# Feed-forward stage: hidden-state transposes moved from TensorE to transposing DMAs, with deeper buffers, fixed PSUM banks and re-indexed waits

A Trainium2 kernel in raw Bass, reviewed for correctness before it was run.

## The reference

~~~python
import numpy as np
import jax
import jax.numpy as jnp
def _softmax(x, axis=-1):
    return jax.nn.softmax(x, axis=axis)
def _gelu(x):
    return jax.nn.gelu(x, approximate=True)
def _silu(x):
    return jax.nn.silu(x)
def _sigmoid(x):
    return jax.nn.sigmoid(x)
def _layernorm(x, axis=-1, eps=1e-05):
    m = jnp.mean(x, axis=axis, keepdims=True)
    v = jnp.var(x, axis=axis, keepdims=True)
    return (x - m) / jnp.sqrt(v + eps)
def _scatter_add(tgt, idx, src, axis=0):
    return tgt.at[idx].add(src)
def _segment_sum(src, seg, n):
    return jax.ops.segment_sum(src, seg, n)
kernel_name = 'mk_flamingo_gated_d1_seqx_r4_6e78ff'
def setup_inputs(seed: int=0):
    np.random.seed(seed)
    _w = jnp.asarray
    def _rec_inputs():
        import jax
        import jax.numpy as jnp
        _rk = jax.random.key(seed)
        x = 7.22e-05 + 1 * jax.random.normal(jax.random.fold_in(_rk, 1), (16, 256, 512), jnp.float32)
        _lenS = 256 - jax.random.randint(jax.random.fold_in(_rk, 7), (16,), 0, max(1, 256 // 4) + 1, jnp.int32)
        _lenS2 = 256 - jax.random.randint(jax.random.fold_in(_rk, 8), (16,), 0, max(1, 256 // 4) + 1, jnp.int32)
        _ctx_512P = jax.random.normal(jax.random.fold_in(_rk, 11), (16, 16, 128), jnp.float32)
        _ctx_512c = jax.random.dirichlet(jax.random.fold_in(_rk, 511), 0.3 * jnp.ones((16,), jnp.float32), (16, 256))
        _ctx_512t = jnp.einsum('bsk,bkd->bsd', _ctx_512c, _ctx_512P)
        _ctx_512t = _ctx_512t * jax.lax.rsqrt(jnp.mean(jnp.square(_ctx_512t)) + 1e-12) * 0.953939
        ctx_512 = -0.000514642 + 1.00011 * (_ctx_512t + 0.3 * jax.random.normal(jax.random.fold_in(_rk, 611), (16, 256, 128), jnp.float32))
        _g = jax.random.normal(jax.random.fold_in(_rk, 9001), (2, 1), jnp.float32)
        _g = jnp.sign(_g) * jnp.maximum(jnp.abs(_g), 1.0) + (_g == 0) * 1.0
        g_xattn = _g[0]
        g_ffn = _g[1]
        return (x, ctx_512, g_xattn, g_ffn)
    x, ctx_512, g_xattn, g_ffn = _rec_inputs()
    def _L0_xattn_setup():
        import jax, jax.numpy as jnp
        import numpy as np
        B, S, H, NH, L = (2, 512, 512, 16, 128)
        HD = H // NH
        key = jax.random.key(seed)
        k1, k2, k3, k4, k5 = jax.random.split(key, 5)
        scale = 0.02
        return {'q': jax.random.normal(k1, (B, S, H), dtype=jnp.float32), 'latent_kv': jax.random.normal(k2, (B, S, L), dtype=jnp.float32), 'Wq': jax.random.normal(k3, (H, H), dtype=jnp.float32) * scale, 'Wkv_expand': jax.random.normal(k4, (2 * H, L), dtype=jnp.float32) * scale, 'Wout': jax.random.normal(k5, (H, H), dtype=jnp.float32) * scale}
    _L0_xattn_all = _L0_xattn_setup()
    _L0_xattn_in = {k: v for k, v in _L0_xattn_all.items() if k in ('Wq', 'Wkv_expand', 'Wout')}
    del _L0_xattn_all
    def _L0_ffn_setup():
        import jax, jax.numpy as jnp
        import numpy as np
        QMAX = 127.0
        EPS = 1e-08
        def _quant_dequant(v, axis):
            scale = jnp.max(jnp.abs(v), axis=axis, keepdims=True) / QMAX
            scale = jnp.maximum(scale, EPS)
            q = jnp.clip(jnp.round(v / scale), -QMAX, QMAX)
            return q * scale
        def _ste(v, axis):
            return v + jax.lax.stop_gradient(_quant_dequant(v, axis) - v)
        key = jax.random.key(seed)
        k1, k2, k3 = jax.random.split(key, 3)
        H, I = (512, 1408)
        x = jax.random.normal(k1, (4, 512, H), dtype=jnp.float32)
        w_gate_up = jax.random.normal(k2, (2 * I, H), dtype=jnp.float32) * H ** (-0.5)
        w_down = jax.random.normal(k3, (H, I), dtype=jnp.float32) * I ** (-0.5)
        return {'x': x, 'w_gate_up': w_gate_up, 'w_down': w_down}
    _L0_ffn_all = _L0_ffn_setup()
    _L0_ffn_in = {k: v for k, v in _L0_ffn_all.items() if k in ('w_gate_up', 'w_down')}
    del _L0_ffn_all
    return {'x': x, 'ctx_512': ctx_512, 'g_xattn': g_xattn, 'g_ffn': g_ffn, 'L0_xattn_Wq': _L0_xattn_in['Wq'], 'L0_xattn_Wkv_expand': _L0_xattn_in['Wkv_expand'], 'L0_xattn_Wout': _L0_xattn_in['Wout'], 'L0_ffn_w_gate_up': _L0_ffn_in['w_gate_up'], 'L0_ffn_w_down': _L0_ffn_in['w_down']}
def reference(x, ctx_512, g_xattn, g_ffn, L0_xattn_Wq, L0_xattn_Wkv_expand, L0_xattn_Wout, L0_ffn_w_gate_up, L0_ffn_w_down):
    import jax
    import jax.numpy as jnp
    def _L0_xattn_ref(q, latent_kv, Wq, Wkv_expand, Wout):
        import jax, jax.numpy as jnp
        import numpy as np
        B, S, H, NH, L = (2, 512, 512, 16, 128)
        HD = H // NH
        b, sq, _ = q.shape
        sk = latent_kv.shape[1]
        qp = q @ Wq.T
        kv = latent_kv @ Wkv_expand.T
        k, v = jnp.split(kv, 2, axis=-1)
        qh = qp.reshape(b, sq, NH, HD).transpose(0, 2, 1, 3)
        kh = k.reshape(b, sk, NH, HD).transpose(0, 2, 1, 3)
        vh = v.reshape(b, sk, NH, HD).transpose(0, 2, 1, 3)
        inv_sqrt_d = 1.0 / jnp.sqrt(jnp.float32(HD))
        scores = jnp.einsum('bhqd,bhkd->bhqk', qh, kh) * inv_sqrt_d
        causal = jnp.tril(jnp.ones((sq, sk), dtype=bool))
        scores = jnp.where(causal, scores, jnp.finfo(scores.dtype).min)
        attn = jax.nn.softmax(scores, axis=-1)
        out = jnp.einsum('bhqk,bhkd->bhqd', attn, vh)
        out = out.transpose(0, 2, 1, 3).reshape(b, sq, H)
        return out @ Wout.T
    def _L0_ffn_ref(x, w_gate_up, w_down):
        import jax, jax.numpy as jnp
        import numpy as np
        QMAX = 127.0
        EPS = 1e-08
        def _quant_dequant(v, axis):
            scale = jnp.max(jnp.abs(v), axis=axis, keepdims=True) / QMAX
            scale = jnp.maximum(scale, EPS)
            q = jnp.clip(jnp.round(v / scale), -QMAX, QMAX)
            return q * scale
        def _ste(v, axis):
            return v + jax.lax.stop_gradient(_quant_dequant(v, axis) - v)
        I = w_down.shape[1]
        xq = _ste(x, axis=-1)
        w1q = _ste(w_gate_up, axis=-1)
        gate_up = jnp.einsum('bsh,oh->bso', xq, w1q)
        gate, up = (gate_up[..., :I], gate_up[..., I:])
        h = jax.nn.silu(gate) * up
        hq = _ste(h, axis=-1)
        w2q = _ste(w_down, axis=-1)
        return jnp.einsum('bsi,oi->bso', hq, w2q)
    x = x + jnp.tanh(g_xattn[0]) * _L0_xattn_ref(_layernorm(x, axis=-1), ctx_512, L0_xattn_Wq, L0_xattn_Wkv_expand, L0_xattn_Wout)
    x = x + jnp.tanh(g_ffn[0]) * _L0_ffn_ref(_layernorm(x, axis=-1), L0_ffn_w_gate_up, L0_ffn_w_down)
    return x
_drawn_inputs = setup_inputs
def setup_inputs(seed=0):
    import zlib
    import numpy as np
    out = dict(_drawn_inputs(seed))
    spreads = {}
    factors = {'L0_xattn_Wq': 17.048}
    for name, (base, spread) in spreads.items():
        noise = np.random.default_rng([zlib.crc32(name.encode()), seed]).standard_normal(out[name].shape)
        drawn = base * np.exp(spread * noise) if base else spread * noise
        out[name] = jnp.asarray(drawn.astype(out[name].dtype))
    for name, factor in factors.items():
        out[name] = (out[name] * factor).astype(out[name].dtype)
    return out
~~~

## The kernel before

This version passed the check below.

Parts that the change does not touch are left out, as marked.

~~~python
from contextlib import ExitStack
import concourse.bass as bass
from concourse import mybir
F32 = mybir.dt.float32
F32R = mybir.dt.float32r
BF16 = mybir.dt.bfloat16
ALU = mybir.AluOpType
ACT = mybir.ActivationFunctionType
AX = mybir.AxisListType
P = 128
HD = 32
BLOCKS = 4
DMA = 16
ROUND = 12582912.0
QMAX = 127.0
QEPS = 1e-8
LNEPS = 1e-5
MASKED = -1e37
LOWEST = -3e38
def wait_for(eng, sem, count):
    if isinstance(count, int) and count <= 0:
        return
    eng.wait_ge(sem, count)
def stand_alone(eng, passed):
    eng.sem_inc(passed, 1)
def gated_block(nc, x, ctxT, g_xattn, g_ffn, WqT, WkvT, WoT, w1, w2, out):
    B, S, H = x.shape
    L = ctxT.shape[0]
    I = w2.shape[1]
    ST = S // P
    KH = H // P
    NHEAD = H // HD
    GROUPS = NHEAD // BLOCKS
    PAIRS = NHEAD // 2
    CAUSAL = S + P
    NT = B * ST
    W1T = 2 * I // P
    IT = I // P
    SCALE = float(HD) ** -0.5
    assert L == P and ST == 2 and KH == 4 and GROUPS == 4 and 2 * H <= 1024
    CHUNKS = [(0, 512), (512, 512), (1024, I - 1024)]
    HALVES = [(0, 6), (6, IT - 6)]
    MOVES = 3 * BLOCKS
    x1_scratch = nc.dram_tensor("x1_scratch", (NT, P, H), F32, kind="Internal").ap()
    xq_scratch = nc.dram_tensor("xq_scratch", (NT, P, H), BF16, kind="Internal").ap()
    w1_scratch = nc.dram_tensor("w1_scratch", (P, KH, 2 * I), BF16, kind="Internal").ap()
    w2_scratch = nc.dram_tensor("w2_scratch", (P, IT, H), BF16, kind="Internal").ap()
    with ExitStack() as top:
        def place(stack):
            return lambda name, shape, dt: stack.enter_context(nc.sbuf_tensor(name, shape, dt))
        def sem(name):
            return top.enter_context(nc.semaphore(name))
        keep = place(top)
        psum = top.enter_context(nc.psum_tensor("psum", [P, 8, 512], F32))
        def bank16(k):
            return psum[:, k, :].bitcast(BF16)
        passed = {n: sem(n + "_passed") for n in ("sp", "pool", "dve")}
# ... lines 58 to 69 left out
        NW = W1T + KH
        DIAGS, EARLY = 20, 8
# ... lines 72 to 135 left out
        nb2 = inA("nb2", [P, ST], F32)
        am2 = inA("am2", [P, ST], F32)
        sx2 = inA("sx2", [P, ST], F32)
        ri2 = inA("ri2", [P, ST], F32)
        wq_raw = v[:].rearrange("p a t h -> p (a t) h")
        flat = prob[:].rearrange("p a b k h q -> p (a b k h q)")
        wo_raw = flat[:, 0:KH * H].rearrange("p (k h) -> p k h", k=KH)
        wkv_raw = flat[:, KH * H:(KH + 2) * H]
        spread_f = u[:].rearrange("p g c -> p (g c)")[:, 0:GROUPS * P]
        names = """wq_in wkv_in wo_in g_in const sel table split high gate w_loaded w_max w_step w_inv w_kept w_mag
            w_int w_done w_copied w_stored x_loaded c_loaded xres_loaded q_moved k_moved m_moved x1_stored xq_stored
            ones_set t_done q_done k_done v_done s_done mt_done st_done pv_done sums_done bc_done o_done xt_done
            t_hi o_hi q_hi k_hi mt_copied v_copied exp_done u_copied xn2_done xh_done
            t_lo t_copied k_copied max_done nm_hi nm_lo on_done o_lo q_lo k_lo x1_done xt_copied rec_done rec_hi rec_split
            st1 mv1 ve1 ve2 st2 mv2 am2 sx2 sxk ri2
            c_hi c_split sel_done rs1 nb1 rs2 nb2 xm_done xq_done""".split()
        s = {n: sem("a_" + n) for n in names}
        f = {n: sem("f_" + n) for n in """w1_loaded w2_loaded diag bc steps x_loaded0 x_loaded1 x_loaded2 x_loaded3
            x1_loaded0 x1_loaded1 gu_done ht_done d_done silu_done hm_done ht_copied xs a_done c_done hmax hstep hrec
            hinv y_done prod_done hq_done out_done stored0 stored1""".split()}
        def load_x(sp, tile, r):
            sp.dma_start(xqb[:, r].rearrange("p k c -> p (k c)"), xq_scratch[tile]).then_inc(f[f"x_loaded{r}"], DMA)
        def present(batch):
            return not isinstance(batch, int) or 0 <= batch < B
        PIECES = KH + W1T // 2
        w1_rows = w1.rearrange("(m t p) h -> m p t h", t=2, p=P)
        w1_cols = w1_scratch.rearrange("p k (m t c) -> m p t k c", t=2, c=P)
        def is_piece(i):
            return not isinstance(i, int) or 0 <= i < PIECES
        def of_w2(i):
            return isinstance(i, int) and i < KH
        def halves(i):
            return HALVES if of_w2(i) else [(0, KH), (KH, KH)]
        WORK = [("K", 0, 1), ("K", 1, 1), ("Q", 0, 1), ("BC", 0, -1), ("BC", 1, -1), ("Q", 1, 1), ("V", 0, 1),
                ("XT", 0, -2), ("O", 0, -1), ("O", 1, -1), ("V", 1, 1), ("XT", 1, -2), ("T", 0, 2), ("T", 1, 2),
                ("W", 0, 1), ("W", 1, 1)]
        FREED = {"T": "t_copied", "BC": "on_done", "Q": "q_lo", "K": "k_copied", "O": "x1_done", "V": "v_copied",
                 "XT": "xt_copied", "W": "w_copied"}
        BANK = {w[:2]: 6 + i % 2 for i, w in enumerate(WORK)}
        def work_bank(pe, b, what, t):
            i = [w[:2] for w in WORK].index((what, t))
            at, slot = i, b
            while True:
# ... lines 179 to 184 left out
                if is_piece(slot + d) if w == "W" else present(slot + d):
                    wait_for(pe, s[FREED[w]], 2 * (slot + d) + k + 1)
                    break
            return BANK[what, t]
        def run_slots(eng, slot):
            for b in range(-3, B + 2):
                slot(b, b % 2, b // 2)
# ... lines 192 to 195 left out
        with nc.Block() as block:
            @block.sync
            def _(sp):
# ... lines 199 to 206 left out
                def load_piece(i):
                    if of_w2(i):
                        sp.dma_start(wrow[:], w2[i * P:(i + 1) * P, :]).then_inc(s["w_loaded"], DMA)
                    else:
                        sp.dma_start(wrow[:, 0:2 * H].rearrange("p (t h) -> p t h", t=2), w1_rows[i - KH]).then_inc(s["w_loaded"], DMA)
                sp.dma_start(xln[:], x_tok[0]).then_inc(s["x_loaded"], DMA)
                sp.dma_start(wkv_raw, WkvT).then_inc(s["wkv_in"], DMA)
                sp.dma_start(craw[:], c_bat[0]).then_inc(s["c_loaded"], DMA)
# ... lines 215 to 218 left out
                load_piece(0)
                def slot(b, par, turn):
                    nb, tb = b + 1, b - 1
                    if isinstance(b, int) and b == B:
                        sp.wait_ge(s["st_done"], PAIRS * B)
                        sp.wait_ge(s["w_stored"], 2 * DMA * PIECES)
                        sp.dma_start(w1q[:], w1_scratch).then_inc(f["w1_loaded"], DMA)
                        sp.dma_start(w2q[:], w2_scratch).then_inc(f["w2_loaded"], DMA)
                        sp.wait_ge(s["xq_stored"], DMA * (B - 2))
                        for tile in range(2):
# ... lines 229 to 255 left out
                    if present(b + 3) and not (isinstance(b, int) and b == -3):
                        sp.wait_ge(s["t_done"], 2 * (b + 3))
                        stand_alone(sp, passed["sp"])
                        sp.dma_start(xln[:], x_tok[b + 3]).then_inc(s["x_loaded"], DMA)
                    if is_piece(b + 1):
                        for k, (j0, nj) in enumerate(halves(b + 1)):
# ... lines 262 to 265 left out
                            else:
                                dst = w1_cols[b + 1 - KH][:, k]
                            sp.dma_start(dst, wintT[:, j0:j0 + nj, :]).then_inc(s["w_stored"], DMA)
                run_slots(sp, slot)
                sp.wait_ge(s["x1_stored"], DMA * B)
            @block.gpsimd
            def _(pool):
# ... lines 273 to 299 left out
                def rsqrt(mv, ve, rs, nb, n, batch):
                    pool.wait_ge(s["mv" + n], 2 * batch + 2)
                    stand_alone(pool, passed["pool"])
                    pool.tensor_scalar(ve[:], mv[:, :, 1], 1.0, LNEPS, ALU.mult, ALU.add).then_inc(s["ve" + n], 1)
                    pool.tensor_scalar(nb[:], mv[:, :, 0], -1.0, 0.0, ALU.mult, ALU.add).then_inc(s["ve" + n], 1)
                    pool.wait_ge(s["ve" + n], 2 * batch + 2)
                    pool.tensor_tensor(rs[:], ve[:], neg_half[:], ALU.pow).then_inc(s["rs" + n], 1)
                    pool.wait_ge(s["rs" + n], batch + 1)
                    pool.tensor_tensor(nb[:], nb[:], rs[:], ALU.mult).then_inc(s["nb" + n], 1)
                def slot(b, par, turn):
                    tb = b - 1
                    def select(pair):
# ... lines 312 to 324 left out
                    def quantise(t):
                        if present(tb):
                            pool.wait_ge(s["ri2"], 2 * tb + t + 1)
                            stand_alone(pool, passed["pool"])
                            pool.tensor_scalar(xn2[:, t, :], xn2[:, t, :], ri2[:, t:t + 1], ROUND,
                                               ALU.mult, ALU.add).then_inc(s["xm_done"], 1)
                            pool.wait_ge(s["xm_done"], 2 * tb + t + 1)
                            wait_for(pool, s["xt_done"], 2 * tb)
                            stand_alone(pool, passed["pool"])
                            pool.tensor_scalar(xq[:, t, :], xn2[:, t, :], 1.0, -ROUND,
                                               ALU.mult, ALU.add).then_inc(s["xq_done"], 1)
                    def split_context():
                        if present(b + 2):
                            pool.wait_ge(s["c_loaded"], DMA * (b + 3))
                            wait_for(pool, s["v_done"], 2 * (b + 2))
                            stand_alone(pool, passed["pool"])
                            pool.tensor_scalar(c_hi[:], craw[:], 1.0, 0.0, ALU.mult, ALU.add).then_inc(s["c_hi"], 1)
                            pool.wait_ge(s["c_hi"], b + 3)
                            pool.tensor_tensor(c_lo[:], craw[:], c_hi[:].bitcast(F32), ALU.subtract).then_inc(s["c_split"], 1)
# ... lines 344 to 360 left out
                    if is_piece(b + 1):
# ... lines 362 to 364 left out
                        stand_alone(pool, passed["pool"])
                        pool.tensor_scalar(wint[:, 0:n], wrow[:, 0:n], 1.0, -ROUND, ALU.mult, ALU.add).then_inc(s["w_int"], 1)
                    if present(b + 2):
                        wait_for(pool, s["xh_done"], 2 * (b + 2))
# ... lines 369 to 388 left out
            def _(act):
                def high_weights(name, hi, raw):
                    act.wait_ge(s[name + "_in"], DMA)
                    act.activation(hi[:], raw, ACT.Copy).then_inc(s["high"], 1)
                high_weights("wkv", wkv_hi, wkv_raw)
                def keep_steps(first, last):
                    for m in range(first, last):
# ... lines 396 to 398 left out
                        if n0 < n2:
                            act.activation(s1[:, n0 * P:n2 * P], psum[:, m % 4, 0:(n2 - n0) * P],
                                           ACT.Copy).then_inc(f["steps"], 1)
                        n2 = max(n0, n2)
                        if n2 < n1:
                            act.activation(s2[:, (n2 - W1T) * P:(n1 - W1T) * P], psum[:, m % 4, (n2 - n0) * P:(n1 - n0) * P],
                                           ACT.Identity, scale=gates[:, 1:2]).then_inc(f["steps"], 1)
                def slot(b, par, turn):
                    nb, tb = b + 1, b - 1
                    if isinstance(b, int) and b == -1:
# ... lines 409 to 413 left out
                    def high_q(m):
                        if present(nb):
                            act.wait_ge(s["q_done"], 2 * nb + m + 1)
                            wait_for(act, s["q_moved"], DMA * MOVES * nb)
                            act.activation(q_hi[:, 2 * m:2 * m + 2, :],
                                           psum[:, BANK["Q", m], :].rearrange("p (g c) -> p g c", c=S), ACT.Copy).then_inc(s["q_hi"], 1)
                    if present(nb):
                        for m in range(2):
                            bank = psum[:, BANK["K", m], :].rearrange("p (g c) -> p g c", c=S)
                            act.wait_ge(s["k_done"], 2 * nb + m + 1)
                            wait_for(act, s["k_moved"], DMA * MOVES * nb)
                            act.activation(k_hi[:, 2 * m:2 * m + 2, :], bank, ACT.Copy).then_inc(s["k_hi"], 1)
                            wait_for(act, s["k_lo"], 2 * nb)
                            act.wait_ge(s["t_lo"], 2 * (nb + 1))
                            act.activation(both[:, 2 * m:2 * m + 2, :], bank, ACT.Copy).then_inc(s["k_copied"], 1)
                    if isinstance(b, int) and b == -1:
                        act.wait_ge(s["g_in"], 2 * DMA)
                        act.activation(gates[:], graw[:], ACT.Tanh).then_inc(s["gate"], 1)
                    def copy_v(t):
                        if present(nb):
                            act.wait_ge(s["v_done"], 2 * nb + t + 1)
                            wait_for(act, s["pv_done"], GROUPS * (nb - 1))
                            if isinstance(nb, int) and nb == 0:
                                act.wait_ge(s["split"], 2)
                            act.activation(v[:, 1 - par, t, :], psum[:, BANK["V", t], :], ACT.Copy).then_inc(s["v_copied"], 1)
                    high_q(0)
                    if present(tb):
                        for k in range(2):
                            act.wait_ge(s["on_done"], 2 * tb + k + 1)
                            wait_for(act, s["o_done"], 2 * tb)
                            act.activation(o_hi[:, 2 * k:2 * k + 2, :], u[:, 2 * k:2 * k + 2, :], ACT.Copy).then_inc(s["o_hi"], 1)
                    if isinstance(b, int) and b == B:
                        keep_steps(0, EARLY // 4)
# ... lines 447 to 454 left out
                    if present(b):
                        act.wait_ge(s["mt_done"], b + 1)
                        wait_for(act, s["m_moved"], 2 * DMA * b)
                        act.activation(nmT[:], psum[0:2 * NHEAD, 0, 0:S], ACT.Copy).then_inc(s["mt_copied"], 1)
                        act.wait_ge(s["mt_copied"], b + 1)
                        wait_for(act, s["st_done"], PAIRS * (b - 1))
# ... lines 461 to 463 left out
                    def norm1(t):
                        if present(b + 2):
                            act.wait_ge(s["nb1"], b + 3)
                            act.activation(xln[:, t, :], xln[:, t, :], ACT.Identity, scale=rs1[:, t:t + 1],
                                           bias=nb1[:, t:t + 1]).then_inc(s["xh_done"], 1)
                    def high_t(t):
                        if present(b + 2):
# ... lines 471 to 522 left out
            def _(dve):
# ... lines 524 to 529 left out
                def slot(b, par, turn):
# ... lines 531 to 555 left out
                    def normalise(k):
                        if present(tb):
                            dve.wait_ge(s["bc_done"], 2 * tb + k + 1)
                            dve.wait_ge(s["u_copied"], GROUPS * tb + 2 * k + 2)
                            uu = u[:, 2 * k:2 * k + 2, :].rearrange("p g c -> p (g c)")
                            dve.tensor_tensor(uu, psum[:, BANK["BC", k], :], uu, ALU.mult).then_inc(s["on_done"], 1)
                    if present(tb):
                        dve.wait_ge(s["sums_done"], b)
# ... lines 564 to 569 left out
                        dve.scalar_tensor_tensor(out=rec2[:], in0=rec_hi[:].bitcast(F32), scalar=lo_rows[:, 0:1],
                                                 in1=rec[:], op0=ALU.mult, op1=ALU.add).then_inc(s["rec_split"], 1)
                    maxima(0, 4)
                    normalise(0)
# ... lines 574 to 579 left out
                    if present(b):
                        dve.wait_ge(s["max_done"], 2 * NHEAD * (b + 1))
                        wait_for(dve, s["mt_done"], b)
                        dve.tensor_scalar(nm[:, :, 0, :], mx[:, par, :, :], -1.0, None, ALU.mult).then_inc(s["nm_hi"], 1)
                        dve.wait_ge(s["nm_hi"], b + 1)
                        dve.scalar_tensor_tensor(out=nm[:, :, 1, :], in0=mx[:, par, :, :], scalar=-1.0,
                                                 in1=nm[:, :, 0, :].bitcast(F32), op0=ALU.mult,
                                                 op1=ALU.subtract).then_inc(s["nm_lo"], 1)
                    def copy_xq(t):
                        if present(b - 2):
                            dve.wait_ge(s["xt_done"], 2 * (b - 2) + t + 1)
                            wait_for(dve, s["xq_stored"], DMA * (b - 2))
                            dve.tensor_copy(xqT[:, t, :, :].rearrange("p k c -> p (k c)"),
                                            bank16(BANK["XT", t])[:, 0:H]).then_inc(s["xt_copied"], 1)
                    copy_xq(0)
                    if isinstance(b, int) and b == B:
                        dve.wait_ge(s["st_done"], PAIRS * B)
                        for n in range(NW):
                            if n >= DIAGS:
                                dve.wait_ge(f["bc"], n - DIAGS + 1)
                            dve.tensor_scalar(diag[:, n % DIAGS, :], ident[:], w_scale[:, n:n + 1], None,
                                              ALU.mult).then_inc(f["diag"], 1)
                    if present(b + 2):
                        dve.wait_ge(s["x_loaded"], DMA * (b + 3))
                        for t in range(ST):
                            dve.bn_stats(st1[:, t, :], xln[:, t, :]).then_inc(s["st1"], 1)
# ... lines 606 to 609 left out
                    if isinstance(b, int) and b == -1:
                        low_weights(2, wo_hi, wo_lo, wo_raw)
                        dve.wait_ge(s["sel"], 6)
                        dve.tensor_copy(spread[:].rearrange("p g c -> p (g c)"), spread_f).then_inc(s["table"], 1)
                        dve.tensor_reduce(lo_rows[:], lo_tab[:], AX.X, ALU.add).then_inc(s["table"], 1)
                    if isinstance(b, int) and -1 <= b < 1:
                        dve.memset(ks[3 * HD:3 * HD + 2, 1 - par, :, :].bitcast(F32), 1.0).then_inc(s["ones_set"], 1)
                    def residual(t):
                        if present(tb):
# ... lines 619 to 621 left out
                            dve.scalar_tensor_tensor(out=x1[:, t, :], in0=psum[:, bank, :], scalar=gates[:, 0:1],
                                                     in1=x1[:, t, :], op0=ALU.mult, op1=ALU.add).then_inc(s["x1_done"], 1)
                    def measure(t):
                        if present(tb):
# ... lines 626 to 631 left out
                    def step(t):
                        if present(tb):
# ... lines 634 to 639 left out
                            dve.tensor_scalar(sx2[:, t:t + 1], am2[:, t:t + 1], 1.0 / QMAX, QEPS,
                                              ALU.mult, ALU.max).then_inc(s["sx2"], 1)
                            dve.wait_ge(s["sx2"], n)
                            dve.reciprocal(ri2[:, t:t + 1], sx2[:, t:t + 1]).then_inc(s["ri2"], 1)
                            tile = 2 * tb + t
                            at = x_scale[:, tile, :] if isinstance(tile, int) else x_scale[:, bass.ds(tile, 1), :]
                            dve.tensor_copy(at[..., 0:1], sx2[:, t:t + 1]).then_inc(s["sxk"], 1)
                            dve.tensor_scalar(at[..., 1:2], sx2[:, t:t + 1], 1.0 / QMAX, None, ALU.mult).then_inc(s["sxk"], 1)
                    residual(0)
                    residual(1)
# ... lines 650 to 652 left out
                    if is_piece(b + 2):
                        i, n = b + 2, 1 if of_w2(b + 2) else 2
                        dve.wait_ge(s["w_loaded"], DMA * (i + 1))
                        rows = wrow[:] if of_w2(i) else wrow[:, 0:2 * H].rearrange("p (t h) -> p t h", t=2)
                        dve.tensor_reduce(wmax[:, 0:n], rows, AX.X, ALU.max, apply_absolute_value=True).then_inc(s["w_max"], 1)
                        dve.wait_ge(s["w_max"], i + 1)
                        wait_for(dve, s["w_kept"], i)
                        dve.tensor_scalar(wstep[:, 0:n], wmax[:, 0:n], 1.0 / QMAX, QEPS, ALU.mult, ALU.max).then_inc(s["w_step"], 1)
                        dve.wait_ge(s["w_step"], i + 1)
                        wait_for(dve, s["w_mag"], i)
# ... lines 663 to 670 left out
                    if is_piece(b + 1):
                        for k, (j0, nj) in enumerate(halves(b + 1)):
                            dve.wait_ge(s["w_done"], 2 * (b + 1) + k + 1)
                            wait_for(dve, s["w_stored"], 2 * DMA * (b + 1))
                            dve.tensor_copy(wintT[:, j0:j0 + nj, :].rearrange("p j c -> p (j c)"),
                                           bank16(BANK["W", k])[:, 0:nj * P]).then_inc(s["w_copied"], 1)
                run_slots(dve, slot)
            @block.tensor
            def _(pe):
                def product(acc, terms):
                    for n, (lhsT, rhs) in enumerate(terms):
                        last = pe.matmul(acc, lhsT, rhs, start=(n == 0), stop=(n == len(terms) - 1))
                    return last
                pe.wait_ge(s["sel"], 1)
                def slot(b, par, turn):
# ... lines 686 to 703 left out
                    def scores(first, heads):
                        if present(b):
# ... lines 706 to 708 left out
                            for h in range(first, first + heads):
                                if h >= 4:
                                    pe.wait_ge(s["max_done"], 2 * (NHEAD * b + h - 3))
                                else:
                                    wait_for(pe, s["exp_done"], PAIRS * b - (1 if h < 2 else 0))
                                K = 3 * HD
                                pe.matmul(psum[:, h % 4, 0:P], qs[0:K, par, h, 0:P], ks[0:K, par, h, 0:P],
# ... lines 716 to 718 left out
                    def broadcast(k):
                        if present(tb):
# ... lines 721 to 727 left out
                            last.then_inc(s["bc_done"], 1)
                    def project(name, m, half=None):
                        if present(nb):
                            bank = work_bank(pe, b, name, m) if half != 1 else BANK[name, m]
# ... lines 732 to 765 left out
                    def score_pair(pair):
# ... lines 767 to 773 left out
                        K = 3 * HD + 2
# ... lines 775 to 854 left out
                        spread_steps(EARLY, NW)
                    score_pair(2)
                    transposed(0)
                    score_pair(3)
                    weigh(0)
                    score_pair(4)
                    transposed(1)
                    score_pair(5)
                    weigh(1)
                    score_pair(6)
                    score_pair(7)
                    weigh(2)
                    transposed_w(0)
                    transposed_w(1)
                    weigh(3)
                run_slots(pe, slot)
        stage_a.close()
        inB = place(top)
        gate = inB("gate", [P, 2, I], F32)
        up = inB("up", [P, 2, I], F32)
        hq = inB("hq", [P, 2, I], BF16)
        hqT = inB("hqT", [P, 2, IT, P], BF16)
        y = inB("y", [P, 2, H], F32)
        xs = inB("xs", [P, 2, 2], F32)
        hmax = inB("hmax", [P, 2], F32)
        hstep = inB("hstep", [P, 4], F32)
        hrec = inB("hrec", [P, 2], F32)
        hinv = inB("hinv", [P, 2], F32)
        def is_tile(t):
            return not isinstance(t, int) or 0 <= t < NT
        out_tiles = out.rearrange("b (t p) h -> (b t) p h", p=P)
        def run_tiles(eng, slot):
            for t in range(NT + 4):
                slot(t, t % 4, t // 2, t // 4)
        NSTEPS = -(-NW // 4) + (1 if W1T % 4 else 0)
        with nc.Block() as block:
            @block.sync
            def _(sp):
                sp.wait_ge(s["xq_stored"], DMA * B)
                def slot(t, r, turn, lap):
                    if is_tile(t + 2):
                        wait_for(sp, f["gu_done"], 6 * (t - 1))
                        stand_alone(sp, passed["sp"])
                        load_x(sp, t + 2, (r + 2) % 4)
                    if is_tile(t - 3):
                        wait_for(sp, f["out_done"], t - 4)
                        stand_alone(sp, passed["sp"])
                        sp.dma_start(x1b[:, (r - 3) % 2], x1_scratch[t - 3]).then_inc(f[f"x1_loaded{(r - 3) % 2}"], DMA)
                    if is_tile(t - 4):
                        sp.wait_ge(f["out_done"], t - 3)
                        sp.dma_start(out_tiles[t - 4], y[:, r % 2]).then_inc(f[f"stored{r % 2}"], DMA)
                run_tiles(sp, slot)
                for p in range(2):
                    sp.wait_ge(f[f"stored{p}"], DMA * NT // 2)
            @block.gpsimd
            def _(pool):
                def slot(t, r, turn, lap):
                    def product(c):
                        if is_tile(t):
                            o = slice(CHUNKS[c][0], CHUNKS[c][0] + CHUNKS[c][1])
                            pool.wait_ge(f["silu_done"], 3 * t + c + 1)
                            pool.wait_ge(f["c_done"], 3 * t + c + 1)
                            pool.tensor_tensor(up[:, r % 2, o], gate[:, r % 2, o], up[:, r % 2, o],
                                               ALU.mult).then_inc(f["prod_done"], 1)
                    product(0)
                    if is_tile(t - 1):
                        pool.wait_ge(f["hm_done"], t)
                        wait_for(pool, f["ht_done"], 2 * (t - 2))
                        stand_alone(pool, passed["pool"])
                        pool.tensor_scalar(hq[:, (r - 1) % 2, :], up[:, (r - 1) % 2, :], 1.0, -ROUND,
                                           ALU.mult, ALU.add).then_inc(f["hq_done"], 1)
                    product(1)
                    product(2)
                    if is_tile(t - 4):
                        pool.wait_ge(f["y_done"], t - 3)
                        pool.wait_ge(f[f"x1_loaded{r % 2}"], DMA * (turn - 1))
                        pool.tensor_tensor(y[:, r % 2, :], y[:, r % 2, :], x1b[:, r % 2, :],
                                           ALU.add).then_inc(f["out_done"], 1)
                run_tiles(pool, slot)
            @block.scalar
            def _(act):
                def slot(t, r, turn, lap):
                    def silu(c):
                        if is_tile(t):
                            o = slice(CHUNKS[c][0], CHUNKS[c][0] + CHUNKS[c][1])
                            act.wait_ge(f["a_done"], 3 * t + c + 1)
                            act.activation(gate[:, r % 2, o], gate[:, r % 2, o], ACT.Silu).then_inc(f["silu_done"], 1)
                    silu(0)
                    if is_tile(t - 1):
                        act.wait_ge(f["hinv"], t)
                        act.activation(up[:, (r - 1) % 2, :], up[:, (r - 1) % 2, :], ACT.Identity,
                                       scale=hinv[:, (r - 1) % 2:(r - 1) % 2 + 1], bias=round_bias[:, 0:1]).then_inc(f["hm_done"], 1)
                    silu(1)
                    if is_tile(t - 2):
                        for k, (j0, nj) in enumerate(HALVES):
                            act.wait_ge(f["ht_done"], 2 * (t - 2) + k + 1)
                            wait_for(act, f["d_done"], t - 3)
                            act.activation(hqT[:, r % 2, j0:j0 + nj, :].rearrange("p j c -> p (j c)"),
                                           bank16(4 + k)[:, 0:nj * P], ACT.Copy).then_inc(f["ht_copied"], 1)
                    silu(2)
                run_tiles(act, slot)
            @block.vector
            def _(dve):
                dve.wait_ge(f["steps"], NSTEPS)
                def slot(t, r, turn, lap):
                    def chunk(c):
                        if is_tile(t):
                            o, w = CHUNKS[c]
                            if c == 0:
                                at = x_scale[:, t, :] if isinstance(t, int) else x_scale[:, bass.ds(t, 1), :]
                                wait_for(dve, f["hinv"], t - 1)
                                dve.tensor_copy(xs[:, r % 2, :], at).then_inc(f["xs"], 1)
                                dve.wait_ge(f["xs"], t + 1)
                            dve.wait_ge(f["gu_done"], 6 * t + 2 * c + 1)
                            wait_for(dve, f["prod_done"], 3 * (t - 1))
                            dve.scalar_tensor_tensor(out=gate[:, r % 2, o:o + w], in0=psum[:, (2 * r + 2 * c) % 4, 0:w],
                                                     scalar=xs[:, r % 2, 0:1], in1=s1[:, o:o + w], op0=ALU.mult,
                                                     op1=ALU.mult).then_inc(f["a_done"], 1)
                            dve.wait_ge(f["gu_done"], 6 * t + 2 * c + 2)
                            wait_for(dve, f["hq_done"], t - 1)
                            dve.tensor_tensor(up[:, r % 2, o:o + w], psum[:, (2 * r + 2 * c + 1) % 4, 0:w],
                                              s1[:, I + o:I + o + w], ALU.mult).then_inc(f["c_done"], 1)
                    chunk(0)
                    if is_tile(t - 1):
                        p = (r - 1) % 2
                        dve.wait_ge(f["prod_done"], 3 * t)
                        wait_for(dve, f["hstep"], t - 1)
                        dve.tensor_reduce(hmax[:, p:p + 1], up[:, p, :], AX.X, ALU.max,
                                          apply_absolute_value=True).then_inc(f["hmax"], 1)
                        dve.wait_ge(f["hmax"], t)
                        wait_for(dve, f["y_done"], t - 4)
                        q = (r - 1) % 4
                        dve.tensor_scalar(hstep[:, q:q + 1], hmax[:, p:p + 1], xs[:, p, 1:2], QEPS,
                                          ALU.mult, ALU.max).then_inc(f["hstep"], 1)
                        dve.wait_ge(f["hstep"], t)
                        dve.reciprocal(hrec[:, p:p + 1], hstep[:, q:q + 1]).then_inc(f["hrec"], 1)
                        dve.wait_ge(f["hrec"], t)
                        wait_for(dve, f["hm_done"], t - 2)
                        dve.tensor_scalar(hinv[:, p:p + 1], hrec[:, p:p + 1], xs[:, p, 0:1], None,
                                          ALU.mult).then_inc(f["hinv"], 1)
                    chunk(1)
                    if is_tile(t - 4):
                        dve.wait_ge(f["d_done"], t - 3)
                        wait_for(dve, f[f"stored{r % 2}"], DMA * (turn - 2))
                        dve.scalar_tensor_tensor(out=y[:, r % 2, :], in0=psum[:, 6 + r % 2, :],
                                                 scalar=hstep[:, r:r + 1], in1=s2[:], op0=ALU.mult,
                                                 op1=ALU.mult).then_inc(f["y_done"], 1)
                    chunk(2)
                run_tiles(dve, slot)
            @block.tensor
            def _(pe):
                pe.wait_ge(f["steps"], NSTEPS)
                pe.wait_ge(f["w1_loaded"], DMA)
                def slot(t, r, turn, lap):
                    def gate_up(c):
                        if is_tile(t):
                            if c == 0:
                                pe.wait_ge(f[f"x_loaded{r}"], DMA * (lap + 1))
                            o, w = CHUNKS[c]
                            for half in range(2):
                                n = 2 * c + half
                                if n >= 4:
                                    pe.wait_ge(f["a_done"] if half == 0 else f["c_done"], 3 * t + c - 1)
                                else:
                                    wait_for(pe, f["a_done"] if half == 0 else f["c_done"], 3 * (t - 1) + c + 2)
                                for k in range(KH):
                                    last = pe.matmul(psum[:, (2 * r + n) % 4, 0:w], xqb[:, r, k, :],
                                                     w1q[:, k, half * I + o:half * I + o + w],
                                                     start=(k == 0), stop=(k == KH - 1))
                                last.then_inc(f["gu_done"], 1)
                    gate_up(0)
                    if is_tile(t - 2):
                        pe.wait_ge(f["hq_done"], t - 1)
                        for k, (j0, nj) in enumerate(HALVES):
                            wait_for(pe, f["ht_copied"], 2 * (t - 3) + k + 1)
                            for j in range(j0, j0 + nj):
                                last = pe.transpose(bank16(4 + k)[:, (j - j0) * P:(j - j0 + 1) * P],
                                                    hq[:, r % 2, j * P:(j + 1) * P], ident16[:])
                            last.then_inc(f["ht_done"], 1)
                    gate_up(1)
                    gate_up(2)
                    if is_tile(t - 3):
                        if isinstance(t, int) and t == 3:
                            pe.wait_ge(f["w2_loaded"], DMA)
                        pe.wait_ge(f["ht_copied"], 2 * (t - 3) + 2)
                        wait_for(pe, f["y_done"], t - 4)
                        for j in range(IT):
                            last = pe.matmul(psum[:, 6 + (r - 3) % 2, :], hqT[:, (r - 3) % 2, j, :], w2q[:, j, :],
                                             start=(j == 0), stop=(j == IT - 1))
                        last.then_inc(f["d_done"], 1)
                run_tiles(pe, slot)
def kernel(x, ctx_512, g_xattn, g_ffn, L0_xattn_Wq, L0_xattn_Wkv_expand, L0_xattn_Wout, L0_ffn_w_gate_up,
           L0_ffn_w_down):
    import numpy as np
    import concourse.bacc as bacc
    from concourse.bass_utils import run_bass_kernel_spmd
    x = np.asarray(x)
    ctx = np.asarray(ctx_512)
    arrays = {
        "x_dram": np.ascontiguousarray(x),
        "ctxT_dram": np.ascontiguousarray(ctx.reshape(-1, ctx.shape[-1]).T),
        "g_xattn_dram": np.ascontiguousarray(g_xattn),
        "g_ffn_dram": np.ascontiguousarray(g_ffn),
        "WqT_dram": np.ascontiguousarray(np.asarray(L0_xattn_Wq).T),
        "WkvT_dram": np.ascontiguousarray(np.asarray(L0_xattn_Wkv_expand).T),
        "WoT_dram": np.ascontiguousarray(np.asarray(L0_xattn_Wout).T),
# ... lines 1061 to 1064 left out
    args = [nc.dram_tensor(n, a.shape, mybir.dt.from_np(a.dtype), kind="ExternalInput").ap()
            for n, a in arrays.items()]
    out = nc.dram_tensor("out_dram", x.shape, F32, kind="ExternalOutput").ap()
# ... lines 1068 to 1071 left out
~~~

## The change

The second block now transposes the quantised hidden tile with one SP-issued DMA per tile, not with eleven PE transposes and two ScalarE copies. The two freed PSUM banks give each of the six gate/up products its own bank. `gate` and `up` go to three buffers and `hqT` to four so that the engines can run further apart. The per-tile scale is read straight from `x_scale`, and leftovers of a dynamic loop (`r, turn, lap`, `stand_alone`, `xs`) are dropped.

~~~diff
--- before.py
+++ after.py
@@ -150,9 +150,9 @@
             st1 mv1 ve1 ve2 st2 mv2 am2 sx2 sxk ri2
             c_hi c_split sel_done rs1 nb1 rs2 nb2 xm_done xq_done""".split()
         s = {n: sem("a_" + n) for n in names}
         f = {n: sem("f_" + n) for n in """w1_loaded w2_loaded diag bc steps x_loaded0 x_loaded1 x_loaded2 x_loaded3
-            x1_loaded0 x1_loaded1 gu_done ht_done d_done silu_done hm_done ht_copied xs a_done c_done hmax hstep hrec
+            x1_loaded0 x1_loaded1 gu_done ht_moved0 ht_moved1 d_done silu_done hm_done a_done c_done hmax hstep hrec
             hinv y_done prod_done hq_done out_done stored0 stored1""".split()}
         def load_x(sp, tile, r):
             sp.dma_start(xqb[:, r].rearrange("p k c -> p (k c)"), xq_scratch[tile]).then_inc(f[f"x_loaded{r}"], DMA)
         def present(batch):
@@ -869,14 +869,13 @@
                     weigh(3)
                 run_slots(pe, slot)
         stage_a.close()
         inB = place(top)
-        gate = inB("gate", [P, 2, I], F32)
-        up = inB("up", [P, 2, I], F32)
+        gate = inB("gate", [P, 3, I], F32)
+        up = inB("up", [P, 3, I], F32)
         hq = inB("hq", [P, 2, I], BF16)
-        hqT = inB("hqT", [P, 2, IT, P], BF16)
+        hqT = inB("hqT", [P, 4, IT, P], BF16)
         y = inB("y", [P, 2, H], F32)
-        xs = inB("xs", [P, 2, 2], F32)
         hmax = inB("hmax", [P, 2], F32)
         hstep = inB("hstep", [P, 4], F32)
         hrec = inB("hrec", [P, 2], F32)
         hinv = inB("hinv", [P, 2], F32)
@@ -884,163 +883,141 @@
             return not isinstance(t, int) or 0 <= t < NT
         out_tiles = out.rearrange("b (t p) h -> (b t) p h", p=P)
         def run_tiles(eng, slot):
             for t in range(NT + 4):
-                slot(t, t % 4, t // 2, t // 4)
+                slot(t)
         NSTEPS = -(-NW // 4) + (1 if W1T % 4 else 0)
         with nc.Block() as block:
             @block.sync
             def _(sp):
                 sp.wait_ge(s["xq_stored"], DMA * B)
-                def slot(t, r, turn, lap):
+                def slot(t):
                     if is_tile(t + 2):
                         wait_for(sp, f["gu_done"], 6 * (t - 1))
-                        stand_alone(sp, passed["sp"])
-                        load_x(sp, t + 2, (r + 2) % 4)
+                        load_x(sp, t + 2, (t + 2) % 4)
+                    if is_tile(t - 1):
+                        sp.wait_ge(f["hq_done"], t)
+                        wait_for(sp, f["d_done"], t - 4)
+                        sp.dma_start_transpose(hqT[:, (t - 1) % 4], hq[:, (t - 1) % 2, :]).then_inc(f[f"ht_moved{(t - 1) % 2}"], DMA)
                     if is_tile(t - 3):
                         wait_for(sp, f["out_done"], t - 4)
-                        stand_alone(sp, passed["sp"])
-                        sp.dma_start(x1b[:, (r - 3) % 2], x1_scratch[t - 3]).then_inc(f[f"x1_loaded{(r - 3) % 2}"], DMA)
+                        sp.dma_start(x1b[:, (t - 3) % 2], x1_scratch[t - 3]).then_inc(f[f"x1_loaded{(t - 3) % 2}"], DMA)
                     if is_tile(t - 4):
                         sp.wait_ge(f["out_done"], t - 3)
-                        sp.dma_start(out_tiles[t - 4], y[:, r % 2]).then_inc(f[f"stored{r % 2}"], DMA)
+                        sp.dma_start(out_tiles[t - 4], y[:, t % 2]).then_inc(f[f"stored{t % 2}"], DMA)
                 run_tiles(sp, slot)
                 for p in range(2):
                     sp.wait_ge(f[f"stored{p}"], DMA * NT // 2)
             @block.gpsimd
             def _(pool):
-                def slot(t, r, turn, lap):
+                def slot(t):
                     def product(c):
                         if is_tile(t):
                             o = slice(CHUNKS[c][0], CHUNKS[c][0] + CHUNKS[c][1])
                             pool.wait_ge(f["silu_done"], 3 * t + c + 1)
                             pool.wait_ge(f["c_done"], 3 * t + c + 1)
-                            pool.tensor_tensor(up[:, r % 2, o], gate[:, r % 2, o], up[:, r % 2, o],
+                            pool.tensor_tensor(up[:, t % 3, o], gate[:, t % 3, o], up[:, t % 3, o],
                                                ALU.mult).then_inc(f["prod_done"], 1)
                     product(0)
+                    product(1)
+                    product(2)
                     if is_tile(t - 1):
                         pool.wait_ge(f["hm_done"], t)
-                        wait_for(pool, f["ht_done"], 2 * (t - 2))
-                        stand_alone(pool, passed["pool"])
-                        pool.tensor_scalar(hq[:, (r - 1) % 2, :], up[:, (r - 1) % 2, :], 1.0, -ROUND,
+                        wait_for(pool, f[f"ht_moved{(t - 3) % 2}"], DMA * ((t - 3) // 2 + 1))
+                        pool.tensor_scalar(hq[:, (t - 1) % 2, :], up[:, (t - 1) % 3, :], 1.0, -ROUND,
                                            ALU.mult, ALU.add).then_inc(f["hq_done"], 1)
-                    product(1)
-                    product(2)
                     if is_tile(t - 4):
                         pool.wait_ge(f["y_done"], t - 3)
-                        pool.wait_ge(f[f"x1_loaded{r % 2}"], DMA * (turn - 1))
-                        pool.tensor_tensor(y[:, r % 2, :], y[:, r % 2, :], x1b[:, r % 2, :],
+                        pool.wait_ge(f[f"x1_loaded{t % 2}"], DMA * ((t - 4) // 2 + 1))
+                        pool.tensor_tensor(y[:, t % 2, :], y[:, t % 2, :], x1b[:, t % 2, :],
                                            ALU.add).then_inc(f["out_done"], 1)
                 run_tiles(pool, slot)
             @block.scalar
             def _(act):
-                def slot(t, r, turn, lap):
+                def slot(t):
                     def silu(c):
                         if is_tile(t):
                             o = slice(CHUNKS[c][0], CHUNKS[c][0] + CHUNKS[c][1])
                             act.wait_ge(f["a_done"], 3 * t + c + 1)
-                            act.activation(gate[:, r % 2, o], gate[:, r % 2, o], ACT.Silu).then_inc(f["silu_done"], 1)
+                            act.activation(gate[:, t % 3, o], gate[:, t % 3, o], ACT.Silu).then_inc(f["silu_done"], 1)
                     silu(0)
                     if is_tile(t - 1):
                         act.wait_ge(f["hinv"], t)
-                        act.activation(up[:, (r - 1) % 2, :], up[:, (r - 1) % 2, :], ACT.Identity,
-                                       scale=hinv[:, (r - 1) % 2:(r - 1) % 2 + 1], bias=round_bias[:, 0:1]).then_inc(f["hm_done"], 1)
+                        act.activation(up[:, (t - 1) % 3, :], up[:, (t - 1) % 3, :], ACT.Identity,
+                                       scale=hinv[:, (t - 1) % 2:(t - 1) % 2 + 1], bias=round_bias[:, 0:1]).then_inc(f["hm_done"], 1)
                     silu(1)
-                    if is_tile(t - 2):
-                        for k, (j0, nj) in enumerate(HALVES):
-                            act.wait_ge(f["ht_done"], 2 * (t - 2) + k + 1)
-                            wait_for(act, f["d_done"], t - 3)
-                            act.activation(hqT[:, r % 2, j0:j0 + nj, :].rearrange("p j c -> p (j c)"),
-                                           bank16(4 + k)[:, 0:nj * P], ACT.Copy).then_inc(f["ht_copied"], 1)
                     silu(2)
                 run_tiles(act, slot)
             @block.vector
             def _(dve):
                 dve.wait_ge(f["steps"], NSTEPS)
-                def slot(t, r, turn, lap):
+                def slot(t):
                     def chunk(c):
                         if is_tile(t):
                             o, w = CHUNKS[c]
-                            if c == 0:
-                                at = x_scale[:, t, :] if isinstance(t, int) else x_scale[:, bass.ds(t, 1), :]
-                                wait_for(dve, f["hinv"], t - 1)
-                                dve.tensor_copy(xs[:, r % 2, :], at).then_inc(f["xs"], 1)
-                                dve.wait_ge(f["xs"], t + 1)
                             dve.wait_ge(f["gu_done"], 6 * t + 2 * c + 1)
-                            wait_for(dve, f["prod_done"], 3 * (t - 1))
-                            dve.scalar_tensor_tensor(out=gate[:, r % 2, o:o + w], in0=psum[:, (2 * r + 2 * c) % 4, 0:w],
-                                                     scalar=xs[:, r % 2, 0:1], in1=s1[:, o:o + w], op0=ALU.mult,
+                            wait_for(dve, f["prod_done"], 3 * (t - 2))
+                            dve.scalar_tensor_tensor(out=gate[:, t % 3, o:o + w], in0=psum[:, 2 * c, 0:w],
+                                                     scalar=x_scale[:, t, 0:1], in1=s1[:, o:o + w], op0=ALU.mult,
                                                      op1=ALU.mult).then_inc(f["a_done"], 1)
                             dve.wait_ge(f["gu_done"], 6 * t + 2 * c + 2)
-                            wait_for(dve, f["hq_done"], t - 1)
-                            dve.tensor_tensor(up[:, r % 2, o:o + w], psum[:, (2 * r + 2 * c + 1) % 4, 0:w],
+                            wait_for(dve, f["hq_done"], t - 2)
+                            dve.tensor_tensor(up[:, t % 3, o:o + w], psum[:, 2 * c + 1, 0:w],
                                               s1[:, I + o:I + o + w], ALU.mult).then_inc(f["c_done"], 1)
                     chunk(0)
+                    chunk(1)
                     if is_tile(t - 1):
-                        p = (r - 1) % 2
+                        p, q = (t - 1) % 2, (t - 1) % 4
                         dve.wait_ge(f["prod_done"], 3 * t)
                         wait_for(dve, f["hstep"], t - 1)
-                        dve.tensor_reduce(hmax[:, p:p + 1], up[:, p, :], AX.X, ALU.max,
+                        dve.tensor_reduce(hmax[:, p:p + 1], up[:, (t - 1) % 3, :], AX.X, ALU.max,
                                           apply_absolute_value=True).then_inc(f["hmax"], 1)
                         dve.wait_ge(f["hmax"], t)
                         wait_for(dve, f["y_done"], t - 4)
-                        q = (r - 1) % 4
-                        dve.tensor_scalar(hstep[:, q:q + 1], hmax[:, p:p + 1], xs[:, p, 1:2], QEPS,
+                        dve.tensor_scalar(hstep[:, q:q + 1], hmax[:, p:p + 1], x_scale[:, t - 1, 1:2], QEPS,
                                           ALU.mult, ALU.max).then_inc(f["hstep"], 1)
                         dve.wait_ge(f["hstep"], t)
                         dve.reciprocal(hrec[:, p:p + 1], hstep[:, q:q + 1]).then_inc(f["hrec"], 1)
                         dve.wait_ge(f["hrec"], t)
                         wait_for(dve, f["hm_done"], t - 2)
-                        dve.tensor_scalar(hinv[:, p:p + 1], hrec[:, p:p + 1], xs[:, p, 0:1], None,
+                        dve.tensor_scalar(hinv[:, p:p + 1], hrec[:, p:p + 1], x_scale[:, t - 1, 0:1], None,
                                           ALU.mult).then_inc(f["hinv"], 1)
-                    chunk(1)
                     if is_tile(t - 4):
                         dve.wait_ge(f["d_done"], t - 3)
-                        wait_for(dve, f[f"stored{r % 2}"], DMA * (turn - 2))
-                        dve.scalar_tensor_tensor(out=y[:, r % 2, :], in0=psum[:, 6 + r % 2, :],
-                                                 scalar=hstep[:, r:r + 1], in1=s2[:], op0=ALU.mult,
+                        wait_for(dve, f[f"stored{t % 2}"], DMA * (t // 2 - 2))
+                        dve.scalar_tensor_tensor(out=y[:, t % 2, :], in0=psum[:, 6 + t % 2, :],
+                                                 scalar=hstep[:, t % 4:t % 4 + 1], in1=s2[:], op0=ALU.mult,
                                                  op1=ALU.mult).then_inc(f["y_done"], 1)
                     chunk(2)
                 run_tiles(dve, slot)
             @block.tensor
             def _(pe):
                 pe.wait_ge(f["steps"], NSTEPS)
                 pe.wait_ge(f["w1_loaded"], DMA)
-                def slot(t, r, turn, lap):
+                def slot(t):
                     def gate_up(c):
                         if is_tile(t):
                             if c == 0:
-                                pe.wait_ge(f[f"x_loaded{r}"], DMA * (lap + 1))
+                                pe.wait_ge(f[f"x_loaded{t % 4}"], DMA * (t // 4 + 1))
                             o, w = CHUNKS[c]
                             for half in range(2):
                                 n = 2 * c + half
-                                if n >= 4:
-                                    pe.wait_ge(f["a_done"] if half == 0 else f["c_done"], 3 * t + c - 1)
-                                else:
-                                    wait_for(pe, f["a_done"] if half == 0 else f["c_done"], 3 * (t - 1) + c + 2)
+                                wait_for(pe, f["a_done"] if half == 0 else f["c_done"], 3 * (t - 1) + c + 1)
                                 for k in range(KH):
-                                    last = pe.matmul(psum[:, (2 * r + n) % 4, 0:w], xqb[:, r, k, :],
+                                    last = pe.matmul(psum[:, n, 0:w], xqb[:, t % 4, k, :],
                                                      w1q[:, k, half * I + o:half * I + o + w],
                                                      start=(k == 0), stop=(k == KH - 1))
                                 last.then_inc(f["gu_done"], 1)
                     gate_up(0)
-                    if is_tile(t - 2):
-                        pe.wait_ge(f["hq_done"], t - 1)
-                        for k, (j0, nj) in enumerate(HALVES):
-                            wait_for(pe, f["ht_copied"], 2 * (t - 3) + k + 1)
-                            for j in range(j0, j0 + nj):
-                                last = pe.transpose(bank16(4 + k)[:, (j - j0) * P:(j - j0 + 1) * P],
-                                                    hq[:, r % 2, j * P:(j + 1) * P], ident16[:])
-                            last.then_inc(f["ht_done"], 1)
                     gate_up(1)
                     gate_up(2)
                     if is_tile(t - 3):
-                        if isinstance(t, int) and t == 3:
+                        if t == 3:
                             pe.wait_ge(f["w2_loaded"], DMA)
-                        pe.wait_ge(f["ht_copied"], 2 * (t - 3) + 2)
+                        pe.wait_ge(f[f"ht_moved{(t - 3) % 2}"], DMA * ((t - 3) // 2 + 1))
                         wait_for(pe, f["y_done"], t - 4)
                         for j in range(IT):
-                            last = pe.matmul(psum[:, 6 + (r - 3) % 2, :], hqT[:, (r - 3) % 2, j, :], w2q[:, j, :],
+                            last = pe.matmul(psum[:, 6 + (t - 3) % 2, :], hqT[:, (t - 3) % 4, j, :], w2q[:, j, :],
                                              start=(j == 0), stop=(j == IT - 1))
                         last.then_inc(f["d_done"], 1)
                 run_tiles(pe, slot)
 def kernel(x, ctx_512, g_xattn, g_ffn, L0_xattn_Wq, L0_xattn_Wkv_expand, L0_xattn_Wout, L0_ffn_w_gate_up,
~~~

## The check

The check is the build for the chip, then a run in the instruction-level simulator with its race detector on. The run must end, and the outputs must be finite and agree with the reference within bounds. The ways it can end:

A. it passes
B. a data race: two accesses to the same memory (SBUF, PSUM or DRAM) that nothing orders, a PSUM bank conflict among them
C. a semaphore race: a wait that different increments can meet, or an increment or clear that is not ordered with a wait and can change what the wait sees
D. deadlock or hang: instructions wait on each other for ever, whether the build finds the cycle, the simulator stops, or the run times out
E. NaN or inf turns up in an output or on the way
F. wrong values: finite, but they differ from the reference by more than the check allows
G. a read of memory that was never written or still holds another tile's data, or an access out of bounds
H. the build refuses the kernel: no space, an operand or instruction that the hardware rules do not allow, or a check of the builder such as low-precision accumulation
I. the chip stops the program with an error

## The review, before the run

NT is 32, slots run 0..35, and every index is a Python int.

**PSUM.** `gate_up` writes bank `n = 2*c + half`, banks 0–5. DVE reads `2 * c` and `2 * c + 1`. Before tile t overwrites a bank, PE waits for `3 * (t - 1) + c + 1`, exactly the count after chunk c of tile t-1. `a_done` guards the even bank and `c_done` the odd one. Banks 6/7: tile u=t-3 waits for `y_done` ≥ t-4, which covers tile u-2. Banks 4/5 are now first written at t=0. PE has waited for `steps` by then, and the previous block is over. Safe.

**gate/up, three slots.** Tile t reuses tile t-3's slot. `prod_done` ≥ 3*(t-2) covers every product through t-3. `hq_done` ≥ t-2 covers the last reader of `up` for t-3. Safe.

**hq, two slots.** Pool writes tile t-1 after waiting for the transpose of t-3 on `ht_moved{(t-3)%2}` ≥ DMA*((t-3)//2+1). At t=1 and t=2 that count is 0 and is skipped; at t=3 it is 16. Because of this wait, two transposes sharing a semaphore are never in flight together, so the 16-counts are unambiguous.

**hqT, four slots.** The transpose of t-1 waits for `d_done` ≥ t-4, so tile t-5 is consumed. PE waits for the matching `ht_moved` count. All transposes go out from SP, one descriptor stream, so the hazard in the Trainium skill's "DMA: Bandwidth & Descriptors" page (two transposing streams in flight) does not arise.

**Removed `xs` copy and its `hinv` wait.** That wait also ordered DVE's `hrec[p]` reuse. Writing `hrec` for t-1 needs `hinv(t-3)` finished. DVE waits for `prod_done` ≥ 3*t first. Pool's products of t-1 follow its wait for `hm_done` ≥ t-2 in slot t-2, and ACT incremented that only after `hinv` ≥ t-2. The chain also holds at t=32, where no chunk runs. `x_scale` reads are no earlier than the old copy's.

**Small tiles.** `hstep[:, t % 4]` is tile t-4's slot, and its rewrite in slot t+1 waits for `y_done` ≥ t-3. `hinv` waits for `hm_done` ≥ t-2. `y` waits for `stored` ≥ DMA*(t//2-2), the store of t-6. `x1_loaded` count (t-4)//2+1 equals the old turn-1. Safe.

**Deadlock.** In slot t, Pool runs three products and then hq(t-1). That needs hm(t-1) on ACT, between silu(0) and silu(1), and `hinv` from DVE between chunks 1 and 2. Product(2) needs chunk(2), which follows y(t-4). That needs PE's down product in slot t-1, which needs the transpose issued in SP slot t-3. Every cross-engine edge goes to an earlier slot or earlier in the same slot. SP slot t loads x for t+2 before blocking on `hq_done`; tiles 2 and 3 are loaded before anything later needs them. The tail closes: transpose 31 at t=32, down at 34, y and store at 35.

**Space.** The additions are 11,264 bytes for gate/up and 5,632 for `hqT` per partition, in space that the large stage-A buffers gave back. One semaphore fewer is used.

**Numerics.** The hidden values are bf16 integers, and a transpose moves them exactly. The scale operands hold the same values as before.

**Removed `stand_alone`.** It only separated a wait from the next instruction; the waits themselves remain.

**Least trust:** `sp.dma_start_transpose(hqT[:, (t - 1) % 4], hq[:, (t - 1) % 2, :])`. The matmul needs `hqT[p, j, c] = hq[c, j*128+p]` from a 3-D output [128, 11, 128] and a [128, 1408] input. Dtype (2 bytes), partition count, SBUF destination and HWDGE issue all meet the skill page's constraints. Blockwise order is the natural reading, but no shown line proves it. Second is the stage boundary: the last `xq_stored` DMA is waited for only by SP, and the new layout moves the early writes (`up[0..1]`, `hq[0]`). If its source lay in the released area under them, that would be a race. The allocation lines are not shown.

Chances: A 0.74, B 0.07, C 0.02, D 0.03, E 0.01, F 0.05, G 0.01, H 0.06, I 0.01.

Forecast: A.

## The result

The version passed the check. It also gave the right result on a Trainium2 chip.

## Why

The second block is printed almost whole, so its orderings can be closed by reading. NT is 32 and the slots run 0 to 35.

**Transpose layout.** The down product pairs `hqT[:, (t - 3) % 4, j, :]` with `w2q[:, j, :]`, so it needs `hqT[p, j, c] = hq[c, j*128 + p]`. No printed line states that order for a three-dimensional destination. The right results in the simulator and on the chip show that it holds. An order such as `p*11 + j` would have paired hidden values with the wrong columns of `w2`, giving finite wrong outputs (not run). The dtype is two bytes, the destination is SBUF and the issuer is SP, as the Trainium skill's page "DMA: Bandwidth & Descriptors" requires.

**hq, two slots.** Before Pool overwrites the slot of tile t-3 it runs `wait_for(pool, f[f"ht_moved{(t - 3) % 2}"], DMA * ((t - 3) // 2 + 1))`. The counts are 0 for t=1 and t=2, and 16 at t=3. Without this wait, Pool could write under a transpose still reading (not run).

**Two transpose semaphores.** The transposes of tiles t-1 and t may be in flight together, because Pool's write of `hq` for tile t needs only tile t-2 moved. They increment different semaphores. Two of equal parity cannot overlap, because the second needs `hq_done`, which follows Pool's wait on the first. With a single semaphore, increments of a later transpose could have met a wait meant for an earlier one (not run).

**hqT, four slots.** The transpose of tile t-1 reuses the slot of tile t-5. `wait_for(sp, f["d_done"], t - 4)` means tiles through t-5 are consumed. With two slots and the same wait, it would have landed in tile t-3's slot, possibly before that tile's down product had read it (not run).

**gate and up, three slots.** Tile t reuses the slot of tile t-3. `3 * (t - 2)` on `prod_done` and `t - 2` on `hq_done` both cover tile t-3. The same counts with two slots would not have covered tile t-2, whose `up` Pool could still have been reading for `hq` (not run).

**PSUM.** Each of the six products has a fixed bank `n`. PE waits for `3 * (t - 1) + c + 1`, the count reached after DVE's chunk c of tile t-1. Banks 6 and 7 keep their old waits. Banks 4 and 5 are free because the PE transposes are gone.

**The dropped `xs` copy.** Its wait on `hinv` also ordered the reuse of `hrec`. The order survives: `prod_done` at `3 * t` implies that Pool finished slot t-2, where it waited for `hm_done` at t-2. ACT raised that count only after `hinv` reached t-2.

**Progress.** In slot t, Pool's write of `hq` for tile t-1 follows product 2, which needs DVE's chunk 2. Chunk 2 follows `y` for tile t-4, which needs PE's down product in slot t-1. That needs the transpose SP issues in slot t-3. Each of these edges goes to an earlier slot or to an earlier step of the same slot, and the run ended without a hang.

**stand_alone.** No line of the second block waits on `passed`. The earlier version already put two waits in front of Pool's product with nothing between, and it passed.

**Not settled.** Whether the source of the first block's last `xq_stored` DMA lies under the first writes into the new layout is not printed. The race detector reported nothing there. The exact reason `stand_alone` was once used is not shown either.

## On a chip

Silent corruption can arise on hardware when transposing DMAs of two different streams are in flight together. Here all transposes of the second block go out from SP, and the version also gave the right result on a Trainium2 chip. This rests on the skill page "DMA: Bandwidth & Descriptors" for the hazard and on the code for the single issuer.

## The review in hindsight

The forecast was right. The steps that decided it were the slot arithmetic for `hq` and `hqT`, and the observation that "two transposes sharing a semaphore are never in flight together". The review also noticed that deleting `xs` removed a wait that had ordered `hrec`, and rebuilt that order through `prod_done`, `hm_done` and `hinv` instead of assuming it.

It named the three-dimensional transpose layout as the least trusted place. That was fair, since no printed line proves the order and only the run settled it.

One real weakness: "It only separated a wait from the next instruction" was asserted of `stand_alone` without proof. The earlier version offered some evidence: Pool's `product` waited on `silu_done` and `c_done` back to back with no `stand_alone`, and that version passed. No line of the second block waits on `passed`.

## What to carry to other kernels

When a copy and its wait are deleted, list every other buffer that wait happened to order, and find the chain that now does so. When a buffer gains slots, recompute each reuse wait from the last reader of the tile that last held the slot, and check the first trips where the count is zero. When a compute transpose becomes a DMA, check that no two DMAs in flight share a semaphore on which increments of the later one could meet a wait meant for the earlier one, that all transposes come from one issuer or the later stream waits for the earlier stream's full completion count, and that the destination's order matches what the consumer indexes.
